# A change to a kernel

A Trainium2 kernel in raw Bass for eight cores. Each change is traced through the code before it is run; then its result is given, and at the end why.

## The inputs

From the reference program:

~~~python
kernel_name = 'mk_recurrent_d1_jaxref_1024_8ab2b6'
def setup_inputs(seed: int = 0):
    np.random.seed(seed)
    _w = jnp.asarray
    def _L0_attn_setup():
        import jax, jax.numpy as jnp
        import numpy as np
        D_MODEL = 1024
        NUM_HEADS = 16
        D_K = D_MODEL // NUM_HEADS
        ROPE_THETA = 10000.0
        def _apply_rope(t):
            S, dk = (t.shape[-2], t.shape[-1])
            inv_freq = 1.0 / ROPE_THETA ** (jnp.arange(0, dk, 2) / dk)
            angles = jnp.outer(jnp.arange(S), inv_freq)
            cos = jnp.repeat(jnp.cos(angles), 2, axis=-1).astype(t.dtype)
            sin = jnp.repeat(jnp.sin(angles), 2, axis=-1).astype(t.dtype)
            t_even = t[..., 0::2]
            t_odd = t[..., 1::2]
            t_rot = jnp.stack([-t_odd, t_even], axis=-1).reshape(t.shape)
            return t * cos + t_rot * sin
        key = jax.random.key(seed)
        kx, kq, kk, kv, ko = jax.random.split(key, 5)
        B, S = (4, 2048)
        std = (2.0 / (D_MODEL + D_MODEL)) ** 0.5
        def w(k):
            return jax.random.truncated_normal(k, -3.0, 3.0, (D_MODEL, D_MODEL), jnp.float32) * std
        return {'x': jax.random.normal(kx, (B, S, D_MODEL), jnp.float32), 'Wq': w(kq), 'Wk': w(kk), 'Wv': w(kv), 'Wo': w(ko)}
    _L0_attn_in = _L0_attn_setup()
    def _L0_ffn_setup():
        import jax, jax.numpy as jnp
        import numpy as np
        B, S, H, F, G = (8, 2048, 1024, 4096, 128)
        EPS = 1e-05
        def _dequant(q, scales, g):
            K, N = q.shape
            w = (q.astype(jnp.float32) - 128.0).reshape(K // g, g, N) * scales[:, None, :]
            return w.reshape(K, N)
        key = jax.random.key(seed)
        ks = jax.random.split(key, 8)
        x = jax.random.normal(ks[0], (B, S, H), dtype=jnp.float32)
        ln_gamma = jnp.ones((H,), jnp.float32)
        ln_beta = jnp.zeros((H,), jnp.float32)
        fc1_q = jax.random.randint(ks[1], (H, F), 0, 256, dtype=jnp.int32)
        fc2_q = jax.random.randint(ks[2], (F, H), 0, 256, dtype=jnp.int32)
        fc1_scales = jax.random.uniform(ks[3], (H // G, F), jnp.float32) * 0.02 + 0.001
        fc2_scales = jax.random.uniform(ks[4], (F // G, H), jnp.float32) * 0.02 + 0.001
        fc1_bias = jax.random.normal(ks[5], (F,), jnp.float32) * 0.02
        fc2_bias = jax.random.normal(ks[6], (H,), jnp.float32) * 0.02
        return {'x': x, 'ln_gamma': ln_gamma, 'ln_beta': ln_beta, 'fc1_q': fc1_q, 'fc1_scales': fc1_scales, 'fc1_bias': fc1_bias, 'fc2_q': fc2_q, 'fc2_scales': fc2_scales, 'fc2_bias': fc2_bias}
    _L0_ffn_in = _L0_ffn_setup()
    _d = {
        "L0_attn_x": _L0_attn_in["x"],
        "L0_attn_Wq": _L0_attn_in["Wq"],
        "L0_attn_Wk": _L0_attn_in["Wk"],
        "L0_attn_Wv": _L0_attn_in["Wv"],
        "L0_attn_Wo": _L0_attn_in["Wo"],
        "L0_ffn_ln_gamma": _L0_ffn_in["ln_gamma"],
        "L0_ffn_ln_beta": _L0_ffn_in["ln_beta"],
        "L0_ffn_fc1_q": _L0_ffn_in["fc1_q"],
        "L0_ffn_fc1_scales": _L0_ffn_in["fc1_scales"],
        "L0_ffn_fc1_bias": _L0_ffn_in["fc1_bias"],
        "L0_ffn_fc2_q": _L0_ffn_in["fc2_q"],
        "L0_ffn_fc2_scales": _L0_ffn_in["fc2_scales"],
        "L0_ffn_fc2_bias": _L0_ffn_in["fc2_bias"],
    }
    _x0 = _d["L0_attn_x"]
    _d["L0_attn_x"] = jax.random.normal(jax.random.fold_in(jax.random.key(seed), 1), (8, 2048, 1024), dtype=_x0.dtype)
    del _x0
    return _d
~~~

## The kernel

This version passes the check below. Parts that the changes do not touch are left out, as marked.

~~~python
import numpy as np
from contextlib import ExitStack
import concourse.bass as bass
import concourse.mybir as mybir
from concourse.bass_utils import run_bass_kernel_spmd
F32 = mybir.dt.float32
BF16 = mybir.dt.bfloat16
I32 = mybir.dt.int32
AF = mybir.ActivationFunctionType
ALU = mybir.AluOpType
AX = mybir.AxisListType
S = 2048
D = 1024
H = 16
DK = 64
F = 4096
NT = S // 128
NCH = D // 128
NFC = F // 128
NP = H // 2
EPS = 1e-5
LN8 = float(np.log(0.125))
BASE = 16896
TOP = 229344
def fap(t, dims, offset=0):
# ... lines 26 to 32 stand in the diff
    def __init__(self, e):
        self.e = e
        self.past = {}
    def wait_ge(self, sem, value):
        if self.past.get(sem.num, 0) < value:
            self.past[sem.num] = value
            self.e.wait_ge(sem, value)
    def at(self, ins, sem, value):
        if self.past.get(sem.num, 0) < value:
            self.past[sem.num] = value
            ins._wait_ge(sem, value)
        return ins
class Plan:
    def __init__(self):
        self.steps = [(m, qg, c) for m in range(NP) for qg in range(4) for c in range(2 * qg + 2)]
        self.front_late()
# ... lines 49 to 90 stand in the diff
                at += 8 * len(part)
        extra.sort(key=lambda x: x[0])
        self.order = []
        at = 0.0
        while units or extra:
# ... lines 96 to 101 left out
            else:
                self.order.append(units.pop(0))
                at += self.order[-1][0]
# ... lines 105 to 111 stand in the diff
        self.due = {s: [] for s in range(ns + 8)}
        self.dq = {}
        self.use = {}
        self.bank = {}
# ... lines 116 to 133 left out
        def place(piece, s):
# ... lines 135 to 138 left out
            if piece[0] in "qv":
# ... lines 140 to 146 left out
                    return
                end(key, s)
                if piece[0] == "v":
# ... lines 150 to 168 stand in the diff
            while pieces and filled + 0.5 * pieces[0][0] <= target:
# ... lines 170 to 180 stand in the diff
                    done += 1
            if s < LAST_FILL:
                run += weights[s]
# ... lines 184 to 189 left out
def build_nc():
# ... lines 191 to 213 left out
    def at(name, cols, dt, off):
        return nc.alloc_sbuf_tensor_at(name, [128, cols], dt, offset=off).ap().tensor
    pos = [BASE]
    def const(name, cols, dt, size):
        off = pos[0]
        pos[0] += (cols * size + 31) // 32 * 32
        return at(name, cols, dt, off)
# ... lines 221 to 225 left out
    idn_f = const("idn_f", 128, F32, 4)
    msk = const("msk", 128, BF16, 2)
    linv = const("linv", 16, F32, 4)
    hsel = const("hsel", 32, BF16, 2)
    ones_row = const("ones_row", 128, BF16, 2)
# ... lines 231 to 238 left out
    ln8 = const("ln8", 1, F32, 4)
    nm = const("nm", 2, F32, 4)
    nm2 = const("nm2", 4, F32, 4)
    stb = const("stb", 2, BF16, 2)
    negub = const("negub", NP, F32, 4)
# ... lines 244 to 249 stand in the diff
        assert pos[0] <= TOP, pos[0]
        return off
    RA, RB, RC = region(32768), region(2 * NT * VS), region(32768)
    RD = region(16384)
    RE = region(20480)
    RF = region(12288)
    RG = region(16384)
# ... lines 257 to 260 left out
    v_tm = at("v_tm", NT * VS, BF16, RB)
    o_all = at("o_all", NP * S, BF16, RC)
    qb = [[at(f"qk{i}{j}", S, BF16, RD + 8192 * i + 4096 * j) for j in range(2)] for i in range(2)]
    raw = [at(f"raw{j}", S, BF16, RE + 4096 * j) for j in range(2)]
    swp = [at(f"swp{j}", S, BF16, RE + 8192 + 4096 * j) for j in range(2)]
    sq = at("sq", S, BF16, RE + 16384)
# ... lines 267 to 270 left out
    dq_at = [(RK, RK + 8192, RK + 16384), (RK + 4096, RK + 12288, RK + 18432), (RG + 4096, RG + 8192, RG + 12288)]
    dqi = [at(f"dqi{i}", 1024, I32, dq_at[i][0]) for i in range(3)]
    dqs = [at(f"dqs{i}", 1024, F32, dq_at[i][1]) for i in range(3)]
# ... lines 274 to 280 stand in the diff
    hsin = at("hsin_sb", S, F32, RG + 8192)
    g2_rep = at("g2_rep", S, BF16, RG)
    w2a = at("w2a", 16 * D, BF16, RB)
# ... lines 284 to 291 left out
    plan = Plan()
    steps = plan.steps
    ns = len(steps)
    n_kt = 2 * ns
    def use(*key):
        return plan.use[key] + 1
    n_use = len(plan.use)
# ... lines 299 to 305 stand in the diff
        return 32 * (k // 3 + 1 if k < N_ATT else (N_ATT - 1 - dq_set(k)) // 3 + 2 + (k - N_ATT) // 2)
    n_jobs = 2 * NFC
    with ExitStack() as es:
        def sem(name):
            return es.enter_context(nc.semaphore(name))
        def sems(name, n):
            return [sem(f"{name}{i}") for i in range(n)]
        ps = [es.enter_context(nc.psum_tensor(f"ps{i}", [128, 1024], F32)) for i in range(4)]
        fb = [ps[3][:, 0:512], ps[3][:, 512:1024]]
        ring = [ps[i][:, 512 * j:512 * (j + 1)] for i in (0, 1) for j in (0, 1)]
        d_x, d_idn, d_msk, d_const, d_ang, d_idf, d_b2 = sems("d_x", 8), sem("d_idn"), sem("d_msk"), sem("d_const"), sem("d_ang"), sem("d_idf"), sem("d_b2")
        d_wqk, d_wv, d_swp, d_swp0, d_swp7 = sems("d_wqk", 2), sems("d_wv", 4), sems("d_swp", 2), sems("d_swp0", 4), sems("d_swp7", 4)
        d_dqin, d_dqout, d_g2row, d_g2rep = sems("d_dqin", 3), sems("d_dqout", 3), sem("d_g2row"), sem("d_g2rep")
# ... lines 319 to 324 stand in the diff
        s_run, s_bprod, s_bln, s_bexp, s_stb, s_g2p, s_g2e = (sem(n) for n in ("s_run", "s_bprod", "s_bln", "s_bexp", "s_stb", "s_g2p", "s_g2e"))
        s_sc, s_exp, s_mask, s_val, s_li, s_o = (sem(n) for n in ("s_sc", "s_exp", "s_mask", "s_val", "s_li", "s_o"))
        s_ot, s_of = sem("s_ot"), sem("s_of")
        s_dq, s_hg, s_h, s_fc1, s_silu = (sem(n) for n in ("s_dq", "s_hg", "s_h", "s_fc1", "s_silu"))
        s_op, s_fc2, s_res, s_z, s_gate, s_gs, s_fin = (sem(n) for n in ("s_op", "s_fc2", "s_res", "s_z", "s_gate", "s_gs", "s_fin"))
# ... lines 330 to 438 left out
        def gpsimd_prog(e):
# ... lines 440 to 450 left out
            def load_wqk(m):
                e.dma_start(out=wqk[m % 2][0][:], in_=wq_d[128 * m:128 * (m + 1), :]).then_inc(d_wqk[m % 2], 16)
                e.dma_start(out=wqk[m % 2][1][:], in_=wk_d[128 * m:128 * (m + 1), :]).then_inc(d_wqk[m % 2], 16)
            def load_wv(p):
                e.dma_start(out=fap(wv[p], [[256, NCH], [1, 256]]),
                            in_=bass.AP(wv_d, 256 * p, [[D, 128], [128 * D, NCH], [1, 256]])).then_inc(d_wv[p], 16)
            def exchange(j, lo, hi, done):
                for a, b in ((0, 32), (32, 0), (64, 96), (96, 64)):
                    e.dma_start(out=swp[j][a:a + 32, lo:hi], in_=raw[j][b:b + 32, lo:hi]).then_inc(done, 16)
            def exchange0(j, tg):
                w.wait_ge(s_raw0, 2 * tg + j + 1)
                exchange(j, 512 * tg, 512 * (tg + 1), d_swp0[tg])
# ... lines 463 to 482 stand in the diff
                for piece in plan.fill[s]:
# ... lines 484 to 490 stand in the diff
                    elif tg == 3:
                        w.wait_ge(s_evac, use("q", m, j, 3))
                        if m > 1:
# ... lines 494 to 510 left out
        def scalar_prog(e):
            w = Waits(e)
            def stats(t):
                w.wait_ge(s_set, 1)
                w.at(e.activation(lnv[:, t:t + 1], mv[:, 2 * t + 1:2 * t + 2], AF.Ln, bias=eps[:, 0:1]),
                     s_ag, t + 1).then_inc(s_lnv, 1)
                w.at(e.activation(r1[:, t:t + 1], lnv[:, t:t + 1], AF.Exp, scale=-0.5), s_lnv, t + 1).then_inc(s_r1, 1)
            def norm(t):
                if t >= 2:
# ... lines 520 to 525 stand in the diff
                     s_T, t + 1).then_inc(s_xn, 1)
            for t in range(NT + 2):
                if t < NT:
# ... lines 529 to 532 left out
                    to_xn(t - 2)
                if t == 6:
# ... lines 535 to 557 stand in the diff
            for s in range(-1, ns):
                if s >= 0:
                    probs(s, 0)
# ... lines 561 to 569 stand in the diff
                    if f >= 3:
                        w.wait_ge(d_yout[f % 3], 16 * (f // 3))
# ... lines 572 to 578 left out
        def vector_prog(e):
# ... lines 580 to 585 left out
            def norm(t):
                w.at(e.tensor_scalar(nb[:, t:t + 1], mv[:, 2 * t:2 * t + 1], r1[:, t:t + 1], -1.0, ALU.mult, ALU.mult),
                     s_r1, t + 1).then_inc(s_nb, 1)
# ... lines 589 to 600 stand in the diff
                for j in range(2):
                    e.tensor_mul(swp[j][:, lo:hi], swp[j][:, lo:hi], sin_t[:, lo:hi])
# ... lines 603 to 608 stand in the diff
                w.wait_ge(s_tab, 4)
                products(512 * tg, 512 * (tg + 1), qb[0], s_cos0, tg, s_rope0)
            def cosines(lo, hi, n):
                w.at(e.tensor_mul(hsin[:, lo:hi], hsin[:, lo:hi], hsin[:, lo:hi]), s_sin2, 1).then_inc(s_tab, 1)
                w.at(e.tensor_scalar(cos_t[:, lo:hi], hsin[:, lo:hi], -2.0, 1.0, ALU.mult, ALU.add), s_tab, n).then_inc(s_tab, 1)
            for t in range(NT + 3):
# ... lines 615 to 618 left out
                if t == 8:
                    cosines(0, S // 2, 1)
                elif t == 9:
                    cosines(S // 2, S, 3)
# ... lines 623 to 639 stand in the diff
            e.tensor_mul(g2t[:], g2t[:], fap(mv, [[2, NT]], offset=1)).then_inc(s_g2p, 1)
            def dequantize(k, out):
                i = dq_set(k)
                w.wait_ge(s_xnb, NT)
                w.wait_ge(s_T, NT)
# ... lines 645 to 649 left out
            def unit_out(m, j, tg):
                n = use("q", m, j, tg)
# ... lines 652 to 660 stand in the diff
                    w.wait_ge(s_use, plan.sq_read[m, j, tg] + 1)
                if m == NP - 1:
                    w.at(e.tensor_mul(sq[:, 512 * j:512 * (j + 1)], raw[j][:, lo:hi], raw[j][:, lo:hi]),
                         s_evac, n).then_inc(s_sq7, 1)
                else:
                    w.at(e.tensor_mul(sq[:], raw[j][:], raw[j][:]), s_evac, n).then_inc(s_sq, 1)
            def v_out(p, t2):
                w.at(e.tensor_copy(fap(v_tm, [[VS, 2], [VW, 4], [1, DK]], offset=2 * VS * t2 + 4 * VW * p),
# ... lines 669 to 675 stand in the diff
            def norm7_out(tg):
                b = plan.bank["norm7", tg]
# ... lines 678 to 693 stand in the diff
                w.at(e.reduce_max(run7[0:1, 0:2] if tg == 0 else run7[0:1, 2:4],
                                  ps[3][0:1, 512 * b:512 * b + 64].rearrange("p (a b) -> p a b", b=32),
                                  axis=AX.X), s_use, n).then_inc(s_evac, 1)
                w.wait_ge(s_evac, n)
# ... lines 698 to 704 stand in the diff
                w.wait_ge(s_use, use("g2"))
                b = plan.bank["g2",]
                e.tensor_copy(g2b[0:16, :], ps[3][0:16, 512 * b:512 * b + 128]).then_inc(s_evac, 1)
            def filler(piece):
                kind = piece[0]
                if kind == "q" and piece[4] == NCH - 1:
                    unit_out(*piece[1:4])
                elif kind == "v" and piece[3:] == (1, NCH - 1):
# ... lines 713 to 718 stand in the diff
                    rows_out(piece[1])
                elif kind == "rows7":
# ... lines 721 to 749 left out
            def masks(s):
                m, qg, c = steps[s]
                for kt in (2 * c, 2 * c + 1):
# ... lines 753 to 758 left out
                    w.at(e.tensor_mul(diag, diag, fap(msk, [[0, 2], [1, 128]])), s_exp, 2 * s + kt - 2 * c + 1).then_inc(s_mask, 1)
            def scale(s):
                m, qg, c = steps[s]
                if c < 2 * qg + 1:
# ... lines 763 to 771 stand in the diff
                     s_val, s + 1).then_inc(s_li, 1)
                w.at(e.tensor_mul(fap(o_all, [[DK, 2], [128, 4], [1, DK]], offset=S * m + 512 * qg),
                                  fap(ps[2], [[512, 2], [VW, 4], [1, DK]]),
                                  fap(linv, [[4, 2], [1, 4], [0, DK]], offset=b)), s_li, g + 1).then_inc(s_o, 1)
            for s in range(-1, ns):
# ... lines 777 to 780 left out
                if s >= 0:
                    for what, a, b in plan.due[s]:
                        if what == "sin":
                            rope_sin(a, b)
                        elif what == "cos":
# ... lines 786 to 797 stand in the diff
                    filler(piece)
                if ns - 11 <= s < ns - 3:
                    gain(s - ns + 11)
# ... lines 801 to 836 left out
        def tensor_prog(e):
# ... lines 838 to 847 left out
            def qk0(j, tg):
                p = ps[2][:, 512 * j:512 * (j + 1)]
                w.wait_ge(d_wqk[0], 32)
                w.wait_ge(s_xn, 4 * tg + 4)
                if tg >= 1:
                    w.wait_ge(s_raw0, 2 * (tg - 1) + j + 1)
                for fc in range(NCH):
                    last = e.matmul(p, wqk[0][j][:, 128 * fc:128 * (fc + 1)], xn[:, S * fc + 512 * tg:S * fc + 512 * (tg + 1)],
                                    start=(fc == 0), stop=(fc == NCH - 1))
                last.then_inc(s_qk0, 1)
            def v_piece(z, p, t, u, fc, free):
                last = e.matmul(z[:, 256 * u:256 * (u + 1)], xn[:, S * fc + 128 * t:S * fc + 128 * (t + 1)],
                                wv[p][:, 256 * fc:256 * (fc + 1)], start=(fc == 0), stop=(fc == NCH - 1),
                                skip_group_check=True)
# ... lines 862 to 864 left out
            def v0(t2):
                w.wait_ge(d_wv[0], 16)
                w.wait_ge(s_xn, 2 * t2 + 2)
                for u in range(2):
# ... lines 869 to 887 stand in the diff
                return w.at(ins, s_evac, plan.prior[key] + 1)
            def unit(m, j, tg, fc):
# ... lines 890 to 894 left out
                last = e.matmul(p, wqk[m % 2][j][:, 128 * fc:128 * (fc + 1)],
# ... lines 896 to 901 left out
            def v_unit(p, t2, u, fc):
                key = ("v", p, t2)
                if (u, fc) == (0, 0):
                    w.wait_ge(d_wv[p], 16)
                    w.wait_ge(s_xn, 2 * t2 + 2)
                last = v_piece(fb[plan.bank[key]], p, 2 * t2 + u, u, fc, lambda ins: bank_free(key, ins))
                if (u, fc) == (1, NCH - 1):
                    last.then_inc(s_use, 1)
# ... lines 910 to 923 stand in the diff
            def rows(m):
                key = ("rows", m)
                b = plan.bank[key]
                w.wait_ge(s_evac, use("norm", m, 0))
                w.wait_ge(s_evac, use("norm", m, 1))
                w.wait_ge(d_idf, 16)
                bank_free(key, e.transpose(ps[3][0:1, 512 * b:512 * b + 128], nm[:, 0:1], idn_f[:]))
                e.transpose(ps[3][0:1, 512 * b + 128:512 * b + 256], nm[:, 1:2], idn_f[:]).then_inc(s_use, 1)
            def spread(key, r):
# ... lines 933 to 938 stand in the diff
                w.wait_ge(s_sq7, 2 * tg + 2)
                for j in range(2):
                    last = e.matmul(ps[3][32 * j:32 * (j + 1), 512 * b:512 * (b + 1)], hsel[:], sq[:, 512 * j:512 * (j + 1)],
                                    start=True, stop=True, tile_position=(0, 32 * j), skip_group_check=True)
                    bank_free(key, last)
                last.then_inc(s_use, 1)
            def rows7(tg):
# ... lines 946 to 950 left out
            def g2_rows():
# ... lines 952 to 955 left out
                bank_free(key, e.transpose(ps[3][0:16, 512 * b:512 * b + 128], g2t[:, 0:16], idn_f[:])).then_inc(s_use, 1)
            def filler(piece):
                kind = piece[0]
                if kind == "q":
                    unit(*piece[1:])
                elif kind == "v":
# ... lines 962 to 967 stand in the diff
                    rows(piece[1])
# ... lines 969 to 977 stand in the diff
                m, qg, c = steps[s]
                kt = 2 * c + i
                off = max(0, 128 * (kt - 4 * qg))
                qa, ka = qb[m % 2]
                if m == 0:
                    w.wait_ge(s_rope0, qg + 1)
                elif m == NP - 1:
                    w.wait_ge(s_rope7, qg + 1)
# ... lines 986 to 992 stand in the diff
                                    qa[r:r + 64, 512 * qg + off:512 * (qg + 1)], start=True, stop=True, tile_position=(r, 0))
                    if s >= 1:
                        w.at(last, s_exp, 2 * s + i - 1)
                last.then_inc(s_sc, 1)
            def values(s):
# ... lines 998 to 1004 stand in the diff
                def block(i, qb, jj):
                    kt = 2 * c + i
                    v_at = VS * kt + VW * (2 * m + jj)
                    p_at = 512 * jj + 128 * qb
                    return e.matmul(ps[2][:, 512 * jj + VW * qb:512 * jj + VW * qb + DK + 1],
                                    pbuf[(2 * s + i) % 6][:, p_at:p_at + 128], v_tm[:, v_at:v_at + DK + 1],
                                    start=(kt == 0 and qb == (1 if qg == 0 else 0)), stop=(kt == 4 * qg + qb),
                                    skip_group_check=True)
                for i in range(2):
                    for qb in range(max(0, 2 * c + i - 4 * qg + 1), 4):
                        for jj in range(2):
                            last = w.at(block(i, qb, jj), s_exp, 2 * s + i + 1)
                for i in range(2):
                    qb = 2 * c + i - 4 * qg
                    if qb >= 0:
                        for jj in range(2):
                            last = w.at(block(i, qb, jj), s_mask, 4 * g + qb + 1)
                last.then_inc(s_val, 1)
            for s in range(-1, ns):
# ... lines 1024 to 1034 stand in the diff
                pt = fb[t % 2].bitcast(BF16)
                w.wait_ge(s_o, 32)
                if t < 2:
                    w.wait_ge(s_evac, n_use)
                for fc in range(NCH):
                    last = e.transpose(pt[:, 128 * fc:128 * (fc + 1)], o_all[:, S * fc + 128 * t:S * fc + 128 * (t + 1)], idn[:])
# ... lines 1041 to 1151 left out
~~~

## The check

Each version is built for the chip and then run in the instruction-level simulator with its race detector on. The run must end, and the outputs must be finite and agree with the reference within bounds. A version can fail by a data race, a semaphore race, a deadlock, NaN or inf, wrong values, a read of memory that it has not written, or a refusal by the build. The simulator fills memory that was never written with NaN and refuses most reads of bytes that still belong to an earlier tile.

## Change 1, to the kernel above

~~~diff
--- before.py
+++ after.py
@@ -26,7 +26,7 @@
     return bass.AP(t, offset, [[t.shape[1], 128]] + [list(d) for d in dims])
 VW = DK + 2
 VS = H * VW
-LEAD = 40.0
+LEAD = 8.0
 LAST_FILL = 147
 N_ATT = 40
 class Waits:
@@ -49,42 +49,42 @@
         self.make_order()
         self.make_steps()
     def front_late(self):
-        late = []
-        self.front = []
-        for t in range(NT + 2):
-            tg, k = divmod(t - 5, 4)
-            if 0 <= tg < 3:
-                if k < 2:
-                    late.append((t + 2, "raw", k, tg))
-                else:
-                    late.append((t + 2, "v", 2 * tg + k - 2, 0))
-                if k == 3:
-                    late.append((t + 3, "square", tg, 0))
-                    late.append((t + (3 if tg > 0 else 5), "rope", tg, 0))
-            self.front.append([x[1:] for x in late if x[0] == t + 1])
-        n = NT + 2
-        while any(x[0] > n for x in late):
-            n += 1
-            self.front.append([x[1:] for x in late if x[0] == n])
+        self.front = [[] for t in range(NT + 3)]
+        for tg in range(3):
+            t = 4 * tg + 6
+            self.front[t].append(("raw", 0, tg))
+            self.front[t + 1].append(("raw", 1, tg))
+            self.front[t + 2].append(("v", 2 * tg, 0))
+            self.front[t + 2].append(("square", tg, 0))
+            self.front[t + 3].append(("v", 2 * tg + 1, 0))
+        for tg in range(2):
+            t = 4 * tg + 8
+            self.front[t + 1].append(("norm", tg, 0))
+            self.front[t + 2].append(("rows", tg, 0))
+            self.front[t + 3].append(("run", tg, 0))
+            self.front[t + 4].append(("stb", tg, 0))
+            self.front[t + 5].append(("negub", tg, 0))
+            self.front[t + 5].append(("rope", tg, 0))
     def make_order(self):
-        blocks = [("v", 1, range(0, 4)), ("q", 1, None), ("q", 2, None), ("v", 1, range(4, 6)),
+        blocks = [("t", 0, 3), ("v", 0, range(6, 8)), ("q", 1, None), ("v", 1, range(0, 4)), ("q", 2, None), ("v", 1, range(4, 6)),
                   ("q", 3, None), ("v", 1, range(6, 8)), ("q", 4, None), ("v", 2, range(0, 6)),
                   ("q", 5, None), ("v", 2, range(6, 8)), ("q", 6, None),
-                  ("v", 3, range(0, 6)), ("t", 0, None), ("t", 1, None),
-                  ("t", 2, None), ("v", 3, range(6, 8)), ("t", 3, None)]
-        extra = [(0.0, 1.0, ("norm", 0, 0)), (4.0, 1.0, ("norm", 0, 1)), (9.0, 0.2, ("rows", 0)),
-                 (20.0, 0.1, ("spread", 0)), (44.0, 0.1, ("g2",))]
+                  ("v", 3, range(0, 6)), ("t", 7, 0), ("t", 7, 1),
+                  ("t", 7, 2), ("v", 3, range(6, 8)), ("t", 7, 3)]
+        extra = [(1.0, 0.5, ("norm0", 2)), (10.0, 0.1, ("rows0", 2)), (25.0, 0.1, ("spread0", 2)),
+                 (60.0, 0.1, ("g2",))]
         units = []
         at = 0.0
         for what, m, part in blocks:
             if what == "q":
-                extra += [(at + 42, 1.0, ("norm", m, 0)), (at + 70, 1.0, ("norm", m, 1)),
-                          (at + 76, 0.2, ("rows", m)), (at + 91, 0.1, ("spread", m))]
+                extra += [(at + 42, 1.0, ("norm", m, 0)), (at + (68 if m == 1 else 70), 1.0, ("norm", m, 1)),
+                          (at + (73 if m == 1 else 76), 0.2, ("rows", m)), (at + (83 if m == 1 else 91), 0.1, ("spread", m))]
                 units += [(1.0, ("q", m, j, tg, fc)) for j in range(2) for tg in range(4) for fc in range(NCH)]
                 at += 64
             elif what == "t":
-                extra += [(at + 22, 0.5, ("norm7", m)), (at + 31, 0.1, ("rows7", m)), (at + 46, 0.1, ("spread7", m))]
-                units += [(1.0, ("q", NP - 1, j, m, fc)) for j in range(2) for fc in range(NCH)]
+                extra += [(at + 22, 0.5, (f"norm{m}", part)), (at + 31, 0.1, (f"rows{m}", part)),
+                          (at + 46, 0.1, (f"spread{m}", part))]
+                units += [(1.0, ("q", m, j, part, fc)) for j in range(2) for fc in range(NCH)]
                 at += 16
             else:
                 units += [(0.5, ("v", m, t2, u, fc)) for t2 in part for u in range(2) for fc in range(NCH)]
@@ -105,7 +105,11 @@
     def weight(self, m, qg, c):
         w = 1.5 if c == 2 * qg + 1 else 3.5 if c == 2 * qg else 4.0
         w += 1.5 if c == 0 else 0.0
-        return 1.15 * w if m == 0 else w
+        return 1.25 * w if m == 0 else w
+    def quiet(self, s):
+        while self.steps[s][2] < 2:
+            s += 1
+        return s
     def make_steps(self):
         ns = len(self.steps)
         self.fill = {s: [] for s in range(-1, ns)}
@@ -150,19 +154,23 @@
                     return
                 _, m, j, tg = key
                 self.sq_read[(m, j, tg)] = sq_use
-                if m == NP - 1:
+                if m == 0:
+                    if j == 1:
+                        self.due[s + 4].append(("rope0", tg, 0))
+                elif m == NP - 1:
                     if j == 1:
                         self.due[s + 5].append(("rope7", tg, 0))
                 elif tg == 3:
                     sin = s + (4 if m == 5 else 5)
-                    add = max(sin + 2, 20 * (m - 1))
+                    sin = self.quiet(sin)
+                    cos = self.quiet(sin + 1)
                     self.due[sin].append(("sin", m, j))
-                    self.due[sin + 1].append(("cos", m, j))
-                    self.due[add].append(("add", m, j))
+                    self.due[cos].append(("cos", m, j))
+                    self.due[self.quiet(max(cos + 1, 20 * (m - 1)))].append(("add", m, j))
                 return
             begin(piece, next_bank % 2)
             end(piece, s)
-            if piece[0] == "norm7" or (piece[0] == "norm" and piece != ("norm", 0, 1)):
+            if piece[0] in ("norm0", "norm", "norm7"):
                 sq_use = self.use[piece]
         def fill_to(target, s):
             nonlocal filled
@@ -170,11 +178,12 @@
                 cost, piece = pieces.pop(0)
                 filled += cost
                 place(piece, s)
+        self.due[1].append(("rope0", 2, 0))
         fill_to(LEAD, -1)
         done = 0
         run = 0.0
         for s in range(ns):
-            if s > 3 and done < N_ATT:
+            if s > 3 and done < N_ATT and (self.quiet(s) == s or (N_ATT * (s + 1)) // (ns - 13) > done + 3):
                 want = (N_ATT * (s + 1)) // (ns - 13)
                 if want > done and (not self.due[s] or want > done + 1):
                     self.dq[s] = done
@@ -244,6 +253,9 @@
     nm7 = const("nm7", 4, F32, 4)
     run7 = const("run7", 4, F32, 4)
     negub7 = const("negub7", 4, F32, 4)
+    nm0 = const("nm0", 4, F32, 4)
+    run0 = const("run0", 4, F32, 4)
+    negub0 = const("negub0", 4, F32, 4)
     def region(size):
         off = pos[0]
         pos[0] += size
@@ -274,7 +286,7 @@
     dqo = [at(f"dqo{i}", 1024, BF16, dq_at[i][2]) for i in range(3)]
     xbuf = ([at(f"xbuf{i}", D, F32, RK + 4096 * i) for i in range(4)]
             + [at(f"xbuf{i + 4}", D, F32, RC + 4096 * i) for i in range(4)])
-    sqb = at("sqb", S, BF16, RF)
+    sqb = at("sqb", S, BF16, RG)
     xnb = [at(f"xnb{i}", D, BF16, RK + 16384 + 2048 * i) for i in range(2)]
     wv = [at(f"wv{p}", NCH * 256, BF16, RC + 4096 * (4 + p)) for p in range(4)]
     ang = at("ang_sb", S, F32, RG)
@@ -299,7 +311,7 @@
     def last_v(p):
         return use("v", p, 7)
     def bound_no(m, tg=0):
-        return m if m < NP - 1 else NP - 1 + tg
+        return tg if m == 0 else m + 3 if m < NP - 1 else NP + 2 + tg
     def dq_set(k):
         return k % 3 if k < N_ATT else k % 2
     def dq_loaded(k):
@@ -319,6 +331,7 @@
         d_w1, d_w2, d_wo, d_yout, d_y = sems("d_w1", 4), sem("d_w2"), sem("d_wo"), sems("d_yout", 3), sems("d_y", 3)
         d_xt, d_out = sems("d_xt", 2), sems("d_out", 2)
         s_set, s_sin2, s_tab = sem("s_set"), sem("s_sin2"), sem("s_tab")
+        s_fn, s_fnout, s_fr, s_fsp, s_fneg, s_run0 = (sem(n) for n in ("s_fn", "s_fnout", "s_fr", "s_fsp", "s_fneg", "s_run0"))
         s_bn, s_ag, s_lnv, s_r1, s_nb, s_xnb, s_T, s_xn = (sem(n) for n in ("s_bn", "s_ag", "s_lnv", "s_r1", "s_nb", "s_xnb", "s_T", "s_xn"))
         s_sin, s_qk0, s_raw0, s_v0, s_v0out, s_sq0, s_cos0, s_rope0 = (sem(n) for n in ("s_sin", "s_qk0", "s_raw0", "s_v0", "s_v0out", "s_sq0", "s_cos0", "s_rope0"))
         s_use, s_evac, s_sq, s_cos, s_rope, s_sq7, s_cos7, s_rope7 = (sem(n) for n in ("s_use", "s_evac", "s_sq", "s_cos", "s_rope", "s_sq7", "s_cos7", "s_rope7"))
@@ -463,20 +476,16 @@
             load_wqk(0)
             load_wv(0)
             for t in range(NT + 3):
-                if t == 15:
-                    w.wait_ge(d_x[14 % 8], 32)
-                    load_wv(1)
-                    load_wqk(1)
                 for what, a, b in plan.front[t]:
                     if what == "raw":
                         exchange0(a, b)
-            exchange0(0, 3)
-            exchange0(1, 3)
+            load_wqk(1)
+            load_wv(1)
             for s in range(-1, ns):
                 if s in (3, 24, 46):
                     w.wait_ge(s_sc, 2 * s)
                     if s == 3:
-                        w.wait_ge(s_qk0, 8)
+                        w.wait_ge(s_use, use("q", 0, 1, 3))
                         load_wqk(2)
                     else:
                         load_wv(2 if s == 24 else 3)
@@ -484,7 +493,10 @@
                     if piece[0] != "q" or piece[4] < NCH - 1:
                         continue
                     _, m, j, tg, _ = piece
-                    if m == NP - 1:
+                    if m == 0:
+                        w.wait_ge(s_evac, use("q", 0, j, tg))
+                        exchange(j, 512 * tg, 512 * (tg + 1), d_swp0[tg])
+                    elif m == NP - 1:
                         w.wait_ge(s_evac, use("q", m, j, tg))
                         w.wait_ge(s_rope, 2 * (NP - 3) + j + 1)
                         exchange(j, 512 * tg, 512 * (tg + 1), d_swp7[tg])
@@ -520,6 +532,15 @@
                     w.wait_ge(s_T, t - 1)
                 w.at(e.activation(xnb[t % 2][:], xbuf[t % 8][:], AF.Identity, bias=nb[:, t:t + 1],
                                   scale=r1[:, t:t + 1]), s_nb, t + 1).then_inc(s_xnb, 1)
+            def v0_out(t2):
+                w.at(e.activation(fap(v_tm, [[VS, 2], [VW, 4], [1, DK]], offset=2 * VS * t2),
+                                  ps[t2 % 2][:, 0:512].rearrange("p (a b c) -> p a b c", a=2, b=4), AF.Copy),
+                     s_v0, t2 + 1).then_inc(s_v0out, 1)
+            def bound(r):
+                w.wait_ge(s_set, 2)
+                w.at(e.activation(nm2[0:1, 3:4], nm2[0:1, 2:3], AF.Ln), s_bprod, r + 1).then_inc(s_bln, 1)
+                w.at(e.activation(nm2[0:1, 2:3], nm2[0:1, 3:4], AF.Exp, scale=0.5, bias=ln8[0:1, 0:1]),
+                     s_bln, r + 1).then_inc(s_bexp, 1)
             def to_xn(t):
                 w.at(e.activation(fap(xn, [[S, NCH], [1, 128]], offset=128 * t),
                                   fb[t % 2].bitcast(BF16).rearrange("p (a b) -> p a b", b=128), AF.Copy),
@@ -535,23 +556,28 @@
                     w.wait_ge(d_ang, 16)
                     e.activation(hsin[:], ang[:], AF.Sin, scale=0.5).then_inc(s_sin2, 1)
                     e.activation(sin_t[:], ang[:], AF.Sin).then_inc(s_sin, 1)
+                for what, a, _ in plan.front[t]:
+                    if what == "v":
+                        v0_out(a)
+                    elif what == "run":
+                        bound(a)
             w.wait_ge(s_g2p, 2)
             e.activation(lnv[:], g2t[:], AF.Ln, bias=eps[:, 0:1]).then_inc(s_g2e, 1)
             w.wait_ge(s_g2e, 1)
             e.activation(g2t[:], lnv[:], AF.Exp, scale=-0.5).then_inc(s_g2e, 1)
-            def bound(r):
-                w.wait_ge(s_set, 2)
-                w.at(e.activation(nm2[0:1, 3:4], nm2[0:1, 2:3], AF.Ln), s_bprod, r + 1).then_inc(s_bln, 1)
-                w.at(e.activation(nm2[0:1, 2:3], nm2[0:1, 3:4], AF.Exp, scale=0.5, bias=ln8[0:1, 0:1]),
-                     s_bln, r + 1).then_inc(s_bexp, 1)
             def probs(s, i):
                 m, qg, c = steps[s]
                 n_done = 2 * s + i
                 kt = 2 * c + i
                 off = max(0, 128 * (kt - 4 * qg))
                 n = 512 - off
-                w.wait_ge(s_evac, use("spread7", qg) if m == NP - 1 else use("spread", m))
-                bias = negub7[:, qg:qg + 1] if m == NP - 1 else negub[:, m:m + 1]
+                if m == 0 and qg < 2:
+                    w.wait_ge(s_fneg, qg + 1)
+                elif m == 0:
+                    w.wait_ge(s_evac, use("spread0", qg))
+                else:
+                    w.wait_ge(s_evac, use("spread7", qg) if m == NP - 1 else use("spread", m))
+                bias = negub0[:, qg:qg + 1] if m == 0 else negub7[:, qg:qg + 1] if m == NP - 1 else negub[:, m:m + 1]
                 w.at(e.activation(fap(pbuf[n_done % 6], [[512, 2], [1, n]], offset=off),
                                   fap(ps[i], [[512, 2], [1, n]], offset=off), AF.Exp, bias=bias, scale=0.125),
                      s_sc, n_done + 1).then_inc(s_exp, 1)
@@ -561,9 +587,11 @@
                     probs(s, 1)
                 for piece in plan.fill[s]:
                     if piece[0] == "rows":
-                        bound(piece[1])
+                        bound(bound_no(piece[1]))
+                    elif piece[0] == "rows0":
+                        bound(bound_no(0, piece[1]))
                     elif piece[0] == "rows7":
-                        bound(NP - 1 + piece[1])
+                        bound(bound_no(NP - 1, piece[1]))
             for f in range(NFC):
                 for tg in range(4):
                     n = 4 * f + tg
@@ -589,12 +617,9 @@
             def raw0(j, tg):
                 w.at(e.tensor_copy(raw[j][:, 512 * tg:512 * (tg + 1)], ps[2][:, 512 * j:512 * (j + 1)]),
                      s_qk0, 2 * tg + j + 1).then_inc(s_raw0, 1)
-            def v0_out(t2):
-                w.at(e.tensor_copy(fap(v_tm, [[VS, 2], [VW, 4], [1, DK]], offset=2 * VS * t2),
-                                   ps[t2 % 2][:, 0:512].rearrange("p (a b c) -> p a b c", a=2, b=4)),
-                     s_v0, t2 + 1).then_inc(s_v0out, 1)
             def square0(tg):
                 lo, hi = 512 * tg, 512 * (tg + 1)
+                w.wait_ge(s_sin, 1)
                 w.at(e.tensor_mul(sq[:, lo:hi], raw[0][:, lo:hi], raw[0][:, lo:hi]), s_raw0, 2 * tg + 2).then_inc(s_sq0, 1)
                 e.tensor_mul(sqb[:, lo:hi], raw[1][:, lo:hi], raw[1][:, lo:hi]).then_inc(s_sq0, 1)
             def products(lo, hi, target, s_prod, n, s_sum):
@@ -603,6 +628,24 @@
                     e.tensor_mul(raw[j][:, lo:hi], raw[j][:, lo:hi], cos_t[:, lo:hi]).then_inc(s_prod, 1)
                 w.at(e.tensor_add(target[0][:, lo:hi], raw[0][:, lo:hi], swp[0][:, lo:hi]), s_prod, 2 * n + 1)
                 w.at(e.tensor_add(target[1][:, lo:hi], raw[1][:, lo:hi], swp[1][:, lo:hi]), s_prod, 2 * n + 2).then_inc(s_sum, 1)
+            def bound_product(pair):
+                e.tensor_scalar(nm2[0:1, 2:3], pair[:, 0:1], pair[:, 1:2], 1e-18, ALU.mult, ALU.max).then_inc(s_bprod, 1)
+            def bound_negative(r):
+                w.at(e.tensor_scalar(stb[0:1, 0:1], nm2[0:1, 2:3], 1.0, -1.0, ALU.add, ALU.mult),
+                     s_bexp, r + 1).then_inc(s_stb, 1)
+            def norm0(tg):
+                w.at(e.reduce_max(nm0[0:64, tg:tg + 1], ps[tg][0:64, 512:1024], axis=AX.X), s_fn, tg + 1).then_inc(s_fnout, 1)
+            def run_first(tg):
+                w.at(e.reduce_max(run0[0:1, 0:2] if tg == 0 else run0[0:1, 2:4],
+                                  ps[tg][0:1, 512:576].rearrange("p (a b) -> p a b", b=32), axis=AX.X),
+                     s_fr, tg + 1).then_inc(s_run0, 1)
+                w.wait_ge(s_run0, tg + 1)
+                if tg > 0:
+                    e.tensor_max(run0[0:1, 0:2], run0[0:1, 0:2], run0[0:1, 2:4]).then_inc(s_run0, 1)
+                    w.wait_ge(s_run0, tg + 2)
+                bound_product(run0[0:1, 0:2])
+            def negub_first(tg):
+                w.at(e.tensor_copy(negub0[:, tg:tg + 1], ps[tg][:, 576:577]), s_fsp, tg + 1).then_inc(s_fneg, 1)
             def rope0(tg):
                 w.wait_ge(d_swp0[tg], 128)
                 w.wait_ge(s_sin, 1)
@@ -623,17 +666,18 @@
                 for what, a, b in plan.front[t]:
                     if what == "raw":
                         raw0(a, b)
-                    elif what == "v":
-                        v0_out(a)
                     elif what == "square":
                         square0(a)
-                    else:
+                    elif what == "rows":
+                        norm0(a)
+                    elif what == "run":
+                        run_first(a)
+                    elif what == "stb":
+                        bound_negative(a)
+                    elif what == "negub":
+                        negub_first(a)
+                    elif what == "rope":
                         rope0(a)
-            raw0(0, 3)
-            raw0(1, 3)
-            square0(3)
-            v0_out(6)
-            v0_out(7)
             w.wait_ge(s_r1, NT)
             e.tensor_mul(g2t[:], r1[:], r1[:]).then_inc(s_g2p, 1)
             w.wait_ge(s_g2p, 1)
@@ -652,9 +696,12 @@
                 lo, hi = 512 * tg, 512 * (tg + 1)
                 if m > 1:
                     w.wait_ge(s_rope, 2 * (m - 2) + j + 1)
-                else:
+                elif m == 1:
                     w.wait_ge(s_rope0, tg + 1)
                 w.at(e.tensor_copy(raw[j][:, lo:hi], fb[plan.bank["q", m, j, tg]]), s_use, n).then_inc(s_evac, 1)
+                if m == 0:
+                    w.at(e.tensor_mul((sq, sqb)[j][:, lo:hi], raw[j][:, lo:hi], raw[j][:, lo:hi]), s_evac, n).then_inc(s_sq0, 1)
+                    return
                 if m < NP - 1 and tg < 3:
                     return
                 if plan.sq_read[m, j, tg] is not None:
@@ -669,7 +716,7 @@
                                    fb[plan.bank["v", p, t2]].rearrange("p (a b c) -> p a b c", a=2, b=4)),
                      s_use, use("v", p, t2)).then_inc(s_evac, 1)
             def norm_out(m, j):
-                if j == 0 and m > 0:
+                if j == 0 and m > 1:
                     w.wait_ge(s_use, use("rows", m - 1))
                 w.at(e.reduce_max(nm[:, j:j + 1], fb[plan.bank["norm", m, j]], axis=AX.X),
                      s_use, use("norm", m, j)).then_inc(s_evac, 1)
@@ -678,16 +725,28 @@
                 w.at(e.reduce_max(nm7[0:64, tg:tg + 1], ps[3][0:64, 512 * b:512 * (b + 1)], axis=AX.X),
                      s_use, use("norm7", tg)).then_inc(s_evac, 1)
             def bound(r, pair):
-                e.tensor_scalar(nm2[0:1, 2:3], pair[:, 0:1], pair[:, 1:2], 1e-18, ALU.mult, ALU.max).then_inc(s_bprod, 1)
-                w.at(e.tensor_scalar(stb[0:1, 0:1], nm2[0:1, 2:3], 1.0, -1.0, ALU.add, ALU.mult),
-                     s_bexp, r + 1).then_inc(s_stb, 1)
+                bound_product(pair)
+                bound_negative(r)
+            def norm0_out(tg):
+                b = plan.bank["norm0", tg]
+                w.at(e.reduce_max(nm0[0:64, tg:tg + 1], ps[3][0:64, 512 * b:512 * (b + 1)], axis=AX.X),
+                     s_use, use("norm0", tg)).then_inc(s_evac, 1)
+            def rows0_out(tg):
+                n = use("rows0", tg)
+                b = plan.bank["rows0", tg]
+                w.at(e.reduce_max(run0[0:1, 2:4], ps[3][0:1, 512 * b:512 * b + 64].rearrange("p (a b) -> p a b", b=32),
+                                  axis=AX.X), s_use, n).then_inc(s_evac, 1)
+                w.wait_ge(s_evac, n)
+                e.tensor_max(run0[0:1, 0:2], run0[0:1, 0:2], run0[0:1, 2:4]).then_inc(s_run0, 1)
+                w.wait_ge(s_run0, tg + 2)
+                bound(tg, run0[0:1, 0:2])
             def rows_out(m):
                 n = use("rows", m)
                 b = plan.bank["rows", m]
                 w.at(e.reduce_max(nm2[0:1, 0:2], ps[3][0:1, 512 * b:512 * b + 256].rearrange("p (a b) -> p a b", b=128),
                                   axis=AX.X), s_use, n).then_inc(s_evac, 1)
                 w.wait_ge(s_evac, n)
-                bound(m, nm2[0:1, 0:2])
+                bound(bound_no(m), nm2[0:1, 0:2])
             def rows7_out(tg):
                 n = use("rows7", tg)
                 b = plan.bank["rows7", tg]
@@ -698,7 +757,7 @@
                 if tg > 0:
                     e.tensor_max(run7[0:1, 0:2], run7[0:1, 0:2], run7[0:1, 2:4]).then_inc(s_run, 1)
                     w.wait_ge(s_run, tg)
-                bound(NP - 1 + tg, run7[0:1, 0:2])
+                bound(bound_no(NP - 1, tg), run7[0:1, 0:2])
             def spread_out(key, dst):
                 w.at(e.tensor_copy(dst, fb[plan.bank[key]][:, 0:1]), s_use, use(*key)).then_inc(s_evac, 1)
             def g2_out():
@@ -713,6 +772,12 @@
                     v_out(*piece[1:3])
                 elif kind == "norm":
                     norm_out(*piece[1:])
+                elif kind == "norm0":
+                    norm0_out(piece[1])
+                elif kind == "rows0":
+                    rows0_out(piece[1])
+                elif kind == "spread0":
+                    spread_out(piece, negub0[:, piece[1]:piece[1] + 1])
                 elif kind == "norm7":
                     norm7_out(piece[1])
                 elif kind == "rows":
@@ -763,9 +828,7 @@
                     return
                 g = 4 * m + qg
                 w.wait_ge(s_xnb, NT)
-                if m == 4:
-                    w.wait_ge(s_v0, 8)
-                elif m > 4:
+                if m >= 4:
                     w.wait_ge(s_use, last_v(m - 4))
                 b = 8 * (g % 2)
                 w.at(e.reciprocal(fap(linv, [[4, 2], [1, 4]], offset=b), fap(ps[2], [[512, 2], [VW, 4]], offset=DK)),
@@ -786,12 +849,12 @@
                             rope_cos(a, b)
                         elif what == "add":
                             rope_add(a, b)
+                        elif what == "rope0":
+                            rope0(a)
                         elif what == "rope7":
                             rope7(a)
                         else:
                             shift(a)
-                    if s == 1:
-                        rope0(3)
                     if s in plan.dq:
                         dequantize(plan.dq[s], dqo[dq_set(plan.dq[s])][:])
                 for piece in plan.fill[s]:
@@ -869,19 +932,36 @@
                     for fc in range(NCH):
                         last = v_piece(ps[t2 % 2][:, 0:512], 0, 2 * t2 + u, u, fc, lambda ins: w.at(ins, s_v0out, t2 - 1))
                 last.then_inc(s_v0, 1)
+            def norm_first(tg):
+                w.wait_ge(s_sq0, 2 * tg + 2)
+                w.wait_ge(s_set, 2)
+                for j in range(2):
+                    last = e.matmul(ps[tg][32 * j:32 * (j + 1), 512:1024], hsel[:], (sq, sqb)[j][:, 512 * tg:512 * (tg + 1)],
+                                    start=True, stop=True, tile_position=(0, 32 * j), skip_group_check=True)
+                last.then_inc(s_fn, 1)
+            def rows_first(tg):
+                w.wait_ge(s_fnout, tg + 1)
+                w.wait_ge(d_idf, 16)
+                e.transpose(ps[tg][0:1, 512:576], nm0[0:64, tg:tg + 1], idn_f[0:64, 0:64]).then_inc(s_fr, 1)
+            def spread_first(tg):
+                w.wait_ge(s_stb, tg + 1)
+                e.matmul(ps[tg][:, 576:577], ones_row[0:1, :], stb[0:1, 0:1], start=True, stop=True).then_inc(s_fsp, 1)
             for t in range(NT + 2):
                 if 1 <= t <= NT:
                     transposes(t - 1)
+                for what, a, _ in plan.front[t]:
+                    if what == "norm":
+                        norm_first(a)
+                    elif what == "rows":
+                        rows_first(a)
+                    elif what == "stb":
+                        spread_first(a)
                 tg, k = divmod(t - 5, 4)
                 if 0 <= tg < 3:
                     if k < 2:
                         qk0(k, tg)
                     else:
                         v0(2 * tg + k - 2)
-            qk0(0, 3)
-            qk0(1, 3)
-            v0(6)
-            v0(7)
             def bank_free(key, ins):
                 if plan.prior[key] is None:
                     return w.at(ins, s_xn, NT - 1 + plan.bank[key])
@@ -910,14 +990,10 @@
             def norms(m, j):
                 key = ("norm", m, j)
                 b = plan.bank[key]
-                src = sqb if (m, j) == (0, 1) else sq
-                if m == 0:
-                    w.wait_ge(s_sq0, 7 + j)
-                else:
-                    w.wait_ge(s_sq, 2 * (m - 1) + j + 1)
+                w.wait_ge(s_sq, 2 * (m - 1) + j + 1)
                 w.wait_ge(s_set, 2)
                 for tg in range(4):
-                    last = e.matmul(ps[3][32 * tg:32 * (tg + 1), 512 * b:512 * (b + 1)], hsel[:], src[:, 512 * tg:512 * (tg + 1)],
+                    last = e.matmul(ps[3][32 * tg:32 * (tg + 1), 512 * b:512 * (b + 1)], hsel[:], sq[:, 512 * tg:512 * (tg + 1)],
                                     start=True, stop=True, tile_position=(0, 32 * tg), skip_group_check=True)
                     bank_free(key, last)
                 last.then_inc(s_use, 1)
@@ -933,6 +1009,21 @@
                 w.wait_ge(s_stb, r + 1)
                 bank_free(key, e.matmul(fb[plan.bank[key]][:, 0:1], ones_row[0:1, :], stb[0:1, 0:1], start=True,
                                         stop=True)).then_inc(s_use, 1)
+            def norms0(tg):
+                key = ("norm0", tg)
+                b = plan.bank[key]
+                w.wait_ge(s_sq0, 2 * tg + 2)
+                for j in range(2):
+                    last = e.matmul(ps[3][32 * j:32 * (j + 1), 512 * b:512 * (b + 1)], hsel[:], (sq, sqb)[j][:, 512 * tg:512 * (tg + 1)],
+                                    start=True, stop=True, tile_position=(0, 32 * j), skip_group_check=True)
+                    bank_free(key, last)
+                last.then_inc(s_use, 1)
+            def rows0(tg):
+                key = ("rows0", tg)
+                b = plan.bank[key]
+                w.wait_ge(s_evac, use("norm0", tg))
+                bank_free(key, e.transpose(ps[3][0:1, 512 * b:512 * b + 64], nm0[0:64, tg:tg + 1],
+                                           idn_f[0:64, 0:64])).then_inc(s_use, 1)
             def norms7(tg):
                 key = ("norm7", tg)
                 b = plan.bank[key]
@@ -962,6 +1053,12 @@
                     v_unit(*piece[1:])
                 elif kind == "norm":
                     norms(*piece[1:])
+                elif kind == "norm0":
+                    norms0(piece[1])
+                elif kind == "rows0":
+                    rows0(piece[1])
+                elif kind == "spread0":
+                    spread(piece, bound_no(0, piece[1]))
                 elif kind == "norm7":
                     norms7(piece[1])
                 elif kind == "rows":
@@ -969,9 +1066,9 @@
                 elif kind == "rows7":
                     rows7(piece[1])
                 elif kind == "spread":
-                    spread(piece, piece[1])
+                    spread(piece, bound_no(piece[1]))
                 elif kind == "spread7":
-                    spread(piece, NP - 1 + piece[1])
+                    spread(piece, bound_no(NP - 1, piece[1]))
                 elif kind == "g2":
                     g2_rows()
             def scores(s, i):
@@ -986,7 +1083,8 @@
                 else:
                     w.wait_ge(s_rope, 2 * m)
                 if s == 0:
-                    w.wait_ge(s_v0out, 8)
+                    w.wait_ge(s_v0out, 6)
+                    w.wait_ge(s_fneg, 2)
                 for jj in range(2):
                     r = 64 * jj
                     last = e.matmul(ps[i][:, 512 * jj + off:512 * (jj + 1)], ka[r:r + 64, 128 * kt:128 * (kt + 1)],
@@ -998,7 +1096,8 @@
                 m, qg, c = steps[s]
                 g = 4 * m + qg
                 p = m // 2
-                w.wait_ge(*((s_v0out, c + 1) if p == 0 else (s_evac, use("v", p, c))))
+                w.wait_ge(*((s_v0out, c + 1) if p == 0 and c < 6 else (s_evac, use("v", p, c))))
+                w.wait_ge(s_raw0, 6)
                 w.wait_ge(s_set, 1)
                 if c == 0 and g > 0:
                     w.wait_ge(s_o, g)
@@ -1024,11 +1123,9 @@
                 if s >= 0:
                     scores(s, 0)
                     scores(s, 1)
-                    if s > 0 and steps[s][2] == 0:
-                        values(s - 1)
                 for piece in plan.fill[s]:
                     filler(piece)
-                if s > 0 and steps[s][2] > 0:
+                if s > 0:
                     values(s - 1)
             values(ns - 1)
             def o_transposes(t):
~~~

### Trace

1. Hunks in order.
 - `LEAD` goes from 40.0 to 8.0.
 - `front_late` becomes explicit lists. It keeps tg 0..2 of pair 0 in the front and adds norm, rows, run, stb, negub and rope for tg 0 and 1.
 - `make_order`: tg 3 of pair 0 and `("v", 0, range(6, 8))` become fillers. Pair 1's extras move to +68, +73 and +83.
 - `weight` uses 1.25 for m = 0. `quiet(s)` skips steps with c < 2.
 - `place`: rope0 becomes due at s+4, and sin, cos and add go through `quiet`.
 - New constants `nm0`, `run0`, `negub0`. `sqb` moves from RF to RG. `bound_no` is renumbered. Six new semaphores.
 - gpsimd: `load_wqk(1)` and `load_wv(1)` move behind the front, and the tg 3 exchange goes with the filler.
 - scalar: takes `v0_out` and early `bound`. `probs` reads `negub0` for m = 0.
 - vector: first-norm functions; `unit_out` handles m = 0.
 - tensor: `norm_first`, `rows_first`, `spread_first`, `norms0`, `rows0`; `values(s - 1)` always follows the filler.

2. Can the front deadlock or collide in PSUM? For tg 0, tensor t=9 runs `norm_first(0)`, which waits `s_sq0` 2; that comes from vector t=8, whose raw inputs come from tensor t=5 and 6. `rows_first(0)` at t=10 waits `s_fnout` 1, and vector reaches it after `raw0(0,1)`, fed by tensor t=9. `run_first(0)` at vector t=11 feeds scalar `bound(0)` at t=11, then `bound_negative(0)` and `spread_first(0)` at 12, then `negub_first(0)` at 13. The same chain for tg 1 ends at 17, inside every loop. Norms sit in columns 512..1023 of ps[0] and ps[1], a different bank from `v0`. The reuse of these banks by scores closes with `w.wait_ge(s_v0out, 6)` and `w.wait_ge(s_fneg, 2)`.

3. Counts. `s_run0` is 1 after tg 0, 2 then 3 after tg 1, 4 after tg 2 and 5 after tg 3; this fits `w.wait_ge(s_run0, tg + 2)`. Bound numbers run 0..3, then m+3 = 4..9, then 10..13, without a gap. `s_sq0` reaches 6 in the front and 8 with tg 3, as `norms0` expects. The second write of `stb` follows `negub_first(0)`, whose wait on `s_fsp` covers the matmul that read it.

4. Does `sqb` at RG hit `ang` or `g2_rep`? It takes RG..RG+4096, the first half of `ang`. `square0` waits `s_sin` 1, set by the later of the two Sin activations; ScalarE's queue is strict FIFO by the Trainium skill's PSUM page. `g2_rep` has the same bytes, but the `("g2",)` filler stands at 60 and norm0 of tg 3 at 22 in the same tensor stream. The wait of the g2 load is in left-out lines. `dqi2` begins at RG+4096, past the end of `sqb`.

5. The first filler matmul of `("q", 0, 0, 3)` reads xn tiles 12..15. `bank_free` for bank 0 gives only `s_xn` 15. Whether `unit` itself waits for 16 is in left-out lines, so no finding rests on it.

6. Next, the schedule. The filler sum is 16 + 16 + 6*64 + 3*64 + 4*16 = 672 units of cost, plus about 18 of extras and 30 of pads, near 720. Raw weights of one pair sum to 6.5 + 14.5 + 22.5 + 30.5 = 74. With 1.25 for pair 0 the total is 610.5. The last 13 steps (from 147) weigh 47.5, leaving 563. The printed `run += weights[s]` under `s < LAST_FILL`, with `fill_to(LEAD, -1)`, points to a target of 8 + 712/563 * run, a slope of about 1.265. The target line itself is left out. The printed shift of pair 1's spread to +83 fits this reading: 115 + 3.7 = 118.7 falls under the target at s = 18, which is 8 + 1.265*90.6 = 122.6.

7. Are the bounds in time? rows0 of tg 2 stands near 10 (s = 0) and its spread near 25.6 (s = 2), before qg 2 starts at s = 6. Spread0 of tg 3 near 47 lands by about s = 8, before s = 12. Pair 1's spread lands at s = 18, before 20. These close.

8. Is pair 1's rope in time? `scores(20, ·)` is the first step of m = 1 and executes `w.wait_ge(s_rope, 2 * m)`, that is 2. The adds of pair 1, both j, must therefore be issued by vector before it depends on step 20 and later. Pair 1's units begin at 32, so `("q", 1, 1, 3, 7)` is the unit ending at 96, plus extras of about 2.5. It is placed once the target reaches about 98, so run must be about 71.2. Cumulative pair 0 weights are 61.25 at s = 12, 66.25 at 13, 71.25 at 14 and 76.25 at 15. The placement is s = 14.

9. By `sin = s + (4 if m == 5 else 5)`, sin is 19. `quiet(19)` stays 19; cos is `quiet(20)`: steps 20, 21, 22, 23 are (1,0,0), (1,0,1), (1,1,0), (1,1,1), all with c < 2, so the result is 24. Add is `quiet(max(25, 0))`: steps[25] is (1,1,3), giving 25. So the add for j = 1 sits in vector iteration 25.

10. Can vector reach iteration 25 without step 20? Step 21 ends group qg 0 of m = 1, and its `scale` waits `s_val` 22, i.e. `values(21)`. That stands in the tensor stream after `scores(20, 0)`, which waits for `s_rope` 2. The diagonal masks of steps 20 and 21 likewise wait `s_exp` of those steps. Vector blocks before 25, tensor blocks at scores 20, and scalar blocks on `s_sc`. That is a cycle.

11. How sensitive is this to the unseen target line? Placement at 14 gives sin 19 and cos `quiet(20)` = 24; placement at 13 gives add `quiet(20)` = 24. Only s <= 12 escapes, with sin 17, cos 18, add 19, and that would need a target of 98 at run 61.25, a slope of 1.47 against 1.265. For the earlier version, `LEAD` 40 and factor 1.15 give a slope near 1.16, placement about s = 11 or 12 and add at 18 or 19, in time. The count agrees with its passing; the 32 taken from `LEAD` is what moves the end.

12. `values(s - 1)` now after the filler at c = 0: vector's `scale(s - 1)` could stand before the filler that frees a bank. The call's place is in left-out lines, so this stays open.

13. Weighed up: the front's new chains, PSUM banks and `sqb` against `ang` close on printed waits. The rope of pair 1 is scheduled after the scores that need it, on every interleaving, given the linear fill target. The forecast is a deadlock around step 20; steps 5 and 12 are only possible faults.

Verdict before the run: it deadlocks (chance of passing: 22 in 100).

### Result

The version deadlocked.

~~~text
DeadlockException: Deadlock detected!
simulate(): machine quiescent with 24 timeline(s) still parked — deadlock:
  core 0 I-1500: parked on SemWait { wait: SyncWait { sync_type: semaphore, id: 195, ant_name: Some("s_exp"), wait_mode: sem_ge_imm, wait_value: Some(41), wait_reg: None }, receive_overhead_ns: 7 }
  core 0 I-205: parked on SemWait { wait: SyncWait { sync_type: semaphore, id: 202, ant_name: Some("s_dq"), wait_mode: sem_ge_imm, wait_value: Some(6), wait_reg: None }, receive_overhead_ns: 0 }
  core 0 I-3066: parked on SemWait { wait: SyncWait { sync_type: semaphore, id: 183, ant_name: Some("s_rope"), wait_mode: sem_ge_imm, wait_value: Some(2), wait_reg: None }, receive_overhead_ns: 12 }
  core 0 I-790: parked on SemWait { wait: SyncWait { sync_type: semaphore, id: 194, ant_name: Some("s_sc"), wait_mode: sem_ge_imm, wait_value: Some(41), wait_reg: None }, receive_overhead_ns: 8 }
[cut]
~~~

## Trying a fix

Steps 8 to 10 found this fault: tensor waits in scores(20, 0) on `s_rope` 2, scalar on `s_sc` 41, vector on `s_exp` 41, before pair 1's add in iteration 25. The 32 units moved into the filler and the smaller `LEAD` likely make later pairs' ropes and spreads late too.

~~~diff
--- before.py
+++ after.py
@@ -28,5 +28,5 @@
 VS = H * VW
 LEAD = 8.0
-LAST_FILL = 147
+LAST_FILL = 141
 N_ATT = 40
 class Waits:
@@ -106,5 +106,5 @@
         w = 1.5 if c == 2 * qg + 1 else 3.5 if c == 2 * qg else 4.0
         w += 1.5 if c == 0 else 0.0
-        return 1.25 * w if m == 0 else w
+        return 1.9 * w if m == 0 else w
     def quiet(self, s):
         while self.steps[s][2] < 2:
@@ -163,9 +163,10 @@
                 elif tg == 3:
                     sin = s + (4 if m == 5 else 5)
-                    sin = self.quiet(sin)
-                    cos = self.quiet(sin + 1)
+                    calm = self.quiet if m > 1 else (lambda x: x)
+                    sin = calm(sin)
+                    cos = calm(sin + 1)
                     self.due[sin].append(("sin", m, j))
                     self.due[cos].append(("cos", m, j))
-                    self.due[self.quiet(max(cos + 1, 20 * (m - 1)))].append(("add", m, j))
+                    self.due[calm(max(cos + 1, 20 * (m - 1)))].append(("add", m, j))
                 return
             begin(piece, next_bank % 2)
~~~

Under a linear target the slope is about 1.21: pair 1's last unit falls at step 10 and its add at 17. Pairs 2 to 6 add by about 30, 50, 69, 94 and 111, and their spreads land before steps 40 to 120. `LEAD` stays 8. The risks are the target line, which is left out, and a unit that overtakes the previous pair's add: `unit_out(2, 0, 0)` falls near step 15 against an add at 13. Chance of passing: 57 in 100.

The patched version passed the check.

The run confirms that pair 1's adds now come in time; the version was not run on a chip. The patch cures the order by filling pair 0's steps harder, ending the filler at 141 and giving up `quiet` for pair 1. None of these was tested alone, and the placements guess at the left-out target line. By that guess `quiet` would leave the later add of pair 1 at 17, since steps 15 to 17 have c of 3 to 5, so the heavier filling is what moves it. No printed line holds an add below step 20 * m; a bound in `place` is worth adding.

## Why change 1 failed

The rule is the code's own wait, `w.wait_ge(s_rope, 2 * m)` in `scores`: for m from 1 to 6, both adds of pair m must stand in the vector stream ahead of whatever waits on step 20 * m. The parent kept this with a lead of 40 and no `quiet`; its add comes out at 19 if the left-out target is linear. The cycle belongs to the program, so a chip would hang too: the Trainium skill's page "Debugging Trainium Hangs" names unsatisfiable semaphore waits as a usual cause (not run).

The trace in hindsight. The forecast of the trace was right. Step 9 decided it: sin 19, cos 24, add 25, against the step-20 wait. Step 10 names the right cycle; the vector stream stopped at the mask of step 20, before the `scale` wait.

Step 1 is false where it has the change add rope for tg 0 and 1: the old `front_late` already put the rope of tg 0..2 in the front, and the change moves that of tg 2 to `self.due[1]`.

In step 11 the parent's placement is s = 12 and the add 19.

Steps 6 to 9 rest on the left-out target line, and the trace says so. Steps 5 and 12 stay unanswered by the message; the patched version keeps both places and passed.

To carry over. When a static plan is given a smaller lead or a rule that postpones work, compute for each pair the step at which its result is issued and compare it with the first step whose wait needs it.
